# A change to a kernel

A Trainium2 kernel in raw Bass. Each change is traced through the code before it is run; then its result is given, and at the end why.

## The inputs

The reference program's inputs, by name, type and shape:

~~~text
x: float32 [12500, 256]
src: int32 [200000]
dst: int32 [200000]
L0_gnn_eps: float32 [1]
L0_gnn_W1: float32 [256, 512]
L0_gnn_b1: float32 [512]
L0_gnn_W2: float32 [512, 256]
L0_gnn_b2: float32 [256]
L0_gnn_gamma: float32 [256]
L0_gnn_beta: float32 [256]
L0_ffn_gate_w: float32 [256, 8]
L0_ffn_gate_b: float32 [8]
L0_ffn_w1: float32 [8, 256, 1024]
L0_ffn_b1: float32 [8, 1024]
L0_ffn_w2: float32 [8, 1024, 256]
L0_ffn_b2: float32 [8, 256]
~~~

## The kernel

This version passes the check below. Parts that the changes do not touch are left out, as marked.

~~~python
from contextlib import ExitStack
import numpy as np
import concourse.bass as bass
from concourse import mybir
ALU = mybir.AluOpType
ACT = mybir.ActivationFunctionType
AX = mybir.AxisListType
RMAX = bass.bass_isa.ReduceOp.max
F32 = mybir.dt.float32
F16 = mybir.dt.float16
I32 = mybir.dt.int32
P = 128
N = 12500
D = 256
NE = 200000
NX = 8
F = 1024
CAP = -(-5 * N // (4 * NX))
DK = D // P
H1 = 2 * D
H1C = H1 // P
FC = F // P
QT = 4
QN = QT * P
NQ = -(-N // QN)
NB = NQ * QT
ET = -(-NE // P)
EFULL = NE // P
ETAIL = NE - EFULL * P
GT = 8
RG = 4
NG = -(-ET // (GT * RG)) * RG
EP = NG * GT
PAD_DST = NB * P - QN + 255
SLOTS = QN * -(-CAP // QN)
SG = SLOTS // QN
ROW = D + 12
R5 = 5
X_SCALE, W_SCALE, MID_SCALE = 2.0 ** 10, 2.0 ** 8, 2.0 ** 4
EPS = 1e-5
SKIP = float(1 << 24)
assert NQ % R5 == 0 and NG % RG == 0 and D == 2 * P and PAD_DST >= N
def walk(engine, stages, count, ring):
    def step(s):
        for stage, lag in stages:
            if 0 <= s - lag < count:
                stage(s - lag, (s - lag) % ring, (s - lag) // ring)
# ... lines 48 to 55 left out
def wait_count(engine, sem, value, register, step=1):
    if isinstance(value, int):
        engine.wait_ge(sem, value)
    else:
        engine.wait_ge(sem, register)
        engine.reg_add(register, register, step)
def counter(engine, name, start):
    register = engine.alloc_register(name)
    engine.reg_mov(register, start)
    return register
def at(q, n=1):
    return bass.ds(q * n, n)
def kernel_program(nc, x, src, dst, src_tail, dst_tail, eps, W1, b1, W2, b2, gamma, beta, gate_w, gate_b,
                   w1, xb1, w2, xb2, out):
    table = nc.dram_tensor("table", (NB * P, 2 * D), F16, kind="Internal").ap()
    buf = nc.dram_tensor("slot_rows", (NX * SLOTS, ROW), F32, kind="Internal").ap()
    with ExitStack() as whole:
        def keep(name, shape, dt):
            return whole.enter_context(nc.sbuf_tensor(name, shape, dt))
# ... lines 75 to 79 left out
        with ExitStack() as gnn:
            def hold(name, shape, dt):
                return gnn.enter_context(nc.sbuf_tensor(name, shape, dt))
# ... lines 83 to 86 left out
            with ExitStack() as edges:
                def lend(name, shape, dt):
                    return edges.enter_context(nc.sbuf_tensor(name, shape, dt))
# ... lines 90 to 104 left out
def stage_norm(nc, x, src, dst, src_tail, dst_tail, eps, W1, b1, W2, b2, gamma, beta, table,
               ident, epsc, nodes, src_all, dst_all, ctl, base, iota, W1s, W2s, b1s, b2s, gam, bet):
    with ExitStack() as ctx:
        def sb(name, shape, dt):
            return ctx.enter_context(nc.sbuf_tensor(name, shape, dt))
        def sem(name):
            return ctx.enter_context(nc.semaphore(name))
# ... lines 112 to 138 left out
        with nc.Block() as block:
            @block.sync
            def _(sp):
                def load(q, j, rnd):
                    if not (isinstance(rnd, int) and rnd == 0):
                        sp.wait_ge(s_lo, q - R5 + 1)
                        sp.wait_ge(s_term, q - R5 + 1)
                    if isinstance(q, int) and q == NQ - 1:
                        sp.dma_start(xin[:, j, 0, :], x[q * QN:q * QN + P, :]).then_inc(s_x[j], 16)
                        sp.dma_start(xin[0:N - q * QN - P, j, 1, :], x[q * QN + P:N, :]).then_inc(s_x[j], 16)
                    else:
                        sp.dma_start(xin[:, j, :, :],
                                     x[at(q, QN), :].rearrange("(t p) d -> p t d", p=P)).then_inc(s_x[j], 16)
                def store(q, j, rnd):
                    sp.wait_ge(s_lo, q + 1)
                    sp.dma_start(table[at(q, QN), :].rearrange("(t p) d -> p t d", p=P),
                                 pair[:, j, :, :]).then_inc(s_tab[j], 16)
                sp.dma_start(epsb[:, :], eps.unsqueeze(0).broadcast_to((P, 1))).then_inc(s_eps, 16)
                for q in range(2):
                    load(q, q, 0)
# ... lines 159 to 164 left out
                sp.dma_start(src_all[0:ETAIL, EFULL:EFULL + 1], src_tail).then_inc(s_src, 16)
                with sp.Fori(1, NQ // R5 - 1) as it:
                    for j in range(R5):
                        store(it * R5 + j - R5, j, it - 1)
                        load(it * R5 + j, j, it)
                for q in range(NQ - R5, NQ):
                    store(q - R5, q % R5, q // R5 - 1)
# ... lines 172 to 178 left out
            def _(pool):
# ... lines 180 to 184 left out
                nc.gpsimd.memset(ident[:, :], 0.0).then_inc(s_id, 1)
                nc.gpsimd.iota(base[:, :], pattern=[[P, NB]], base=0, channel_multiplier=0,
                               allow_small_or_imprecise_dtypes=True).then_inc(s_const, 1)
                nc.gpsimd.iota(iota[:, :], pattern=[[1, P]], base=0, channel_multiplier=0,
                               allow_small_or_imprecise_dtypes=True).then_inc(s_const, 1)
                pool.wait_ge(s_id, 1)
                nc.gpsimd.affine_select(out=ident[:, :], in_=ident[:, :], compare_op=ALU.not_equal, fill=1.0,
                                        base=0, pattern=[[-1, P]], channel_multiplier=1).then_inc(s_id, 1)
                def term(q, j, rnd):
                    wait_count(pool, s_xn, q + 1, normed)
                    nc.gpsimd.tensor_tensor(nodes[:, at(q), :].rearrange("p a b -> p (a b)"),
                                            xin[:, j, :, :].rearrange("p t d -> p (t d)"),
                                            selfs[:, 0:1].broadcast_to((P, QT * D)), ALU.mult).then_inc(s_term, 1)
                def extremes(q, j, rnd):
                    if isinstance(q, int) and q == R5 - 1:
                        pool.wait_ge(s_ext, 3)
                        nc.gpsimd.partition_all_reduce(allx[:, :, :].rearrange("p a g -> p (a g)"),
                                                       ext[:, :, :].rearrange("p a g -> p (a g)"), P,
                                                       RMAX).then_inc(s_all, 1)
# ... lines 204 to 215 left out
                def std(q, j, rnd):
                    act.wait_ge(s_var, q + 1)
                    nc.scalar.activation(sd[:, j, :], mv[:, j, :, 1], ACT.Sqrt, scale=1.0 / X_SCALE**2,
                                         bias=epsl[:, 0:1]).then_inc(s_std, 1)
                def parts(q, j, rnd):
                    act.wait_ge(s_rst, q * 2 + 2)
                    for t in range(QT):
                        ins = nc.scalar.activation(xin[:, j, t, :], xin[:, j, t, :], ACT.Identity,
                                                   bias=off[:, j, t:t + 1], scale=rsl[:, j, t:t + 1])
                    ins.then_inc(s_xn, 1)
                    if not (isinstance(rnd, int) and rnd == 0):
                        act.wait_ge(s_tab[j], rnd * 16)
                    act.wait_ge(s_xn, q + 1)
                    nc.scalar.activation(pair[:, j, :, 0:D], xin[:, j, :, :], ACT.Identity).then_inc(s_hi, 1)
# ... lines 230 to 233 left out
            def _(dve):
# ... lines 235 to 238 left out
                def stat(q, j, rnd):
                    if isinstance(q, int) and q == NQ - 1:
                        dve.wait_ge(s_x[j], 16 * rnd + 32)
                    else:
                        dve.wait_ge(s_x[j], rnd * 16 + 16)
                    for t in range(QT):
                        ins = nc.vector.bn_stats(st[:, j, t, :], xin[:, j, t, :])
                    ins.then_inc(s_stat, 1)
                    wait_count(dve, s_stat, q + 1, stat_seen)
                    for t in range(QT):
                        ins = nc.vector.bn_aggr(mv[:, j, t, :], st[:, j, t, :])
                    ins.then_inc(s_var, 1)
                def norm(q, j, rnd):
                    dve.wait_ge(s_std, q + 1)
                    nc.vector.reciprocal(rsl[:, j, :], sd[:, j, :]).then_inc(s_rst, 1)
                    dve.wait_ge(s_rst, q * 2 + 1)
                    nc.vector.scalar_tensor_tensor(out=off[:, j, :], in0=mv[:, j, :, 0], scalar=-1.0,
                                                   in1=rsl[:, j, :], op0=ALU.mult, op1=ALU.mult).then_inc(s_rst, 1)
                def low(q, j, rnd):
                    dve.wait_ge(s_hi, q + 1)
                    nc.vector.tensor_tensor(pair[:, j, :, D:2 * D], xin[:, j, :, :], pair[:, j, :, 0:D],
                                            ALU.subtract).then_inc(s_lo, 1)
                def ranges(q, j, rnd):
                    if not isinstance(q, int):
                        return
                    if q == 3:
                        dve.wait_ge(s_dst, 32)
                        nc.vector.tensor_copy(dst_all[:, :], dsti[:, :]).then_inc(s_rng, 1)
                        dve.wait_ge(s_rng, 1)
                        by_group = dst_all[:, :].rearrange("p (g t) -> p g t", t=GT)
                        nc.vector.tensor_reduce(low_of[:, :], by_group, AX.X, ALU.min).then_inc(s_ext, 1)
                        nc.vector.tensor_reduce(ext[:, 1, :], by_group, AX.X, ALU.max).then_inc(s_ext, 1)
                        dve.wait_ge(s_ext, 2)
                        nc.vector.tensor_scalar(ext[:, 0, :], low_of[:, :], -1.0, None, ALU.mult).then_inc(s_ext, 1)
                    if q == NQ - R5:
                        link = [1]
                        def then(ins):
                            link[0] += 1
                            ins.then_inc(s_rng, 1)
                            dve.wait_ge(s_rng, link[0])
                        dve.wait_ge(s_all, 1)
                        nc.vector.tensor_scalar(blki[:, 0, :], allx[:, 0, :], -1.0, None, ALU.mult).then_inc(s_rng, 1)
                        nc.vector.tensor_copy(blki[:, 1, :], allx[:, 1, :]).then_inc(s_rng, 1)
                        link[0] += 2
                        dve.wait_ge(s_rng, link[0])
                        then(nc.vector.tensor_scalar(blks[:, :, :], blki[:, :, :], 7, None, ALU.arith_shift_right))
                        then(nc.vector.memset(sfx[:, :, :], float(NB)))
                        then(nc.vector.tensor_copy(sfx[:, 0, 0:NG - 1], blks[:, 0, 1:NG]))
                        for k in range(8):
                            then(nc.vector.tensor_tensor(sfx[:, (k + 1) % 2, 0:NG], sfx[:, k % 2, 0:NG],
                                                         sfx[:, k % 2, 1 << k:(1 << k) + NG], ALU.min))
                        then(nc.vector.tensor_copy(sfi[:, :], sfx[:, 0, 0:NG]))
                        then(nc.vector.tensor_scalar(sfs[:, :], sfi[:, :], 2, None, ALU.arith_shift_right))
                        then(nc.vector.tensor_scalar(packed[:, 0, :], blks[:, 1, :], 128.0, 128.0, ALU.mult, ALU.add))
                        then(nc.vector.scalar_tensor_tensor(out=packed[:, 1, :], in0=sfs[:, :], scalar=16384.0,
                                                            in1=packed[:, 0, :], op0=ALU.mult, op1=ALU.add))
                        nc.vector.tensor_tensor(ctl[:, 0:NG], packed[:, 1, :], blks[:, 0, :], ALU.add)
                walk(dve, [(stat, 0), (norm, 1), (low, 2), (ranges, 0)], NQ, R5)
def stage_edges(nc, table, buf, ident, nodes, src_all, dst_all, ctl, base, iota, stats, W1s, W2s, b1s, b2s):
    with ExitStack() as ctx:
        def sb(name, shape, dt):
            return ctx.enter_context(nc.sbuf_tensor(name, shape, dt))
        def psum(name, shape, dt):
            return ctx.enter_context(nc.psum_tensor(name, shape, dt))
        def sem(name):
            return ctx.enter_context(nc.semaphore(name))
        HR = 4
        LAG = 2
        LAST = P * -(-(N - (NQ - 1) * QN) // P)
        ZR = 8
        got = sb("e_got", [P, RG, GT, 2 * D], F16)
        idx = sb("e_idx", [P, RG, GT], I32)
        hot = sb("e_hot", [P, HR, GT, P], F16)
        hrow = sb("e_hrow", [P, QT, D], F32)
        hT = sb("e_hT", [P, DK, QN], F32)
        mid = sb("e_mid", [P, H1C, QN], F32)
        zero = sb("e_zero", [P, ZR * ROW], F32)
        sums = psum("e_sums", [P, HR, 2 * D], F32)
        turned = psum("e_turned", [P, DK, QN], F32)
        up = psum("e_up", [P, 2, QN], F32)
        s_flush = sem("e_flush")
        s_free, s_zero, s_zeroed = sem("e_free"), sem("e_zero_s"), sem("e_zeroed")
        s_idx = [sem(f"e_idx{h}") for h in range(2)]
        s_got = [sem(f"e_got{r}") for r in range(RG)]
        s_hot, s_sum, s_add = sem("e_hot_s"), sem("e_sum"), sem("e_add")
        s_hrow, s_turn, s_hT, s_up, s_mid, s_down, s_h2 = (
            sem("e_hrow_s"), sem("e_turn"), sem("e_hT_s"), sem("e_up_s"), sem("e_mid_s"), sem("e_down_s"),
            sem("e_h2"))
        blocks_of = nodes[:, :, :].rearrange("p q (t d) -> p (q t) d", d=D)
        with nc.Block() as block:
            @block.sync
            def _(sp):
                ZERO = NX * SLOTS // (P * ZR)
                def indices(n, h):
                    sp.dma_start(idx[:, 2 * h:2 * h + 2, :],
                                 src_all[:, at(n * 2 + h, 2 * GT)]).then_inc(s_idx[h], 16)
                def next_indices(it):
                    for h in range(2):
                        for r in range(2 * h, 2 * h + 2):
                            sp.wait_ge(s_got[r], it * (16 * GT) + 16 * GT)
                        indices(it + 1, h)
                for h in range(2):
                    indices(0, h)
                sp.wait_ge(s_zero, 1)
                with sp.Fori(0, ZERO) as it:
                    next_indices(it)
                    sp.dma_start(buf[at(it, P * ZR), :].rearrange("(p r) d -> p (r d)", p=P),
                                 zero[:, :]).then_inc(s_zeroed, 16)
                with sp.Fori(ZERO, NG // RG - 1) as it:
                    next_indices(it)
                sp.wait_ge(s_zeroed, 16 * ZERO)
            @block.gpsimd
            def _(pool):
                free = counter(pool, "free", 1)
                have = [counter(pool, f"have{h}", 16) for h in range(2)]
                nc.gpsimd.memset(zero[:, :], 0.0).then_inc(s_zero, 1)
                with pool.Fori(0, NG // RG):
                    for r in range(RG):
                        if r % 2 == 0:
                            pool.wait_ge(s_idx[r // 2], have[r // 2])
                            pool.reg_add(have[r // 2], have[r // 2], 16)
                        pool.wait_ge(s_free, free)
                        pool.reg_add(free, free, 1)
                        for t in range(GT):
                            pool.indirect_dma_start(
                                got[:, r, t, :], None, table,
                                bass.IndirectOffsetOnAxis(ap=idx[:, r, t:t + 1], axis=0)).then_inc(s_got[r], 16)
            @block.tensor
            def _(pe):
                turn = pe.alloc_register("turn")
                done = pe.alloc_register("done")
                pe.reg_mov(turn, 1)
                made = pe.alloc_register("made")
                pe.reg_mov(done, 0)
                pe.reg_mov(made, 0)
                pe.sem_inc(s_free, RG)
                pe.sem_inc(s_turn, 1)
                def transposes(q):
                    pe.wait_ge(s_hrow, q + 1)
                    for k in range(DK):
                        for t in range(QT):
                            ins = nc.tensor.transpose(turned[:, k, t * P:(t + 1) * P],
                                                      hrow[:, t, k * P:(k + 1) * P], ident[:, :])
                    ins.then_inc(s_turn, 1)
# ... lines 383 to 398 left out
                def quad(number):
                    return nc.s_assert_within(number, 0, NQ - 1,
                                              skip_runtime_bounds_check_because="stage_norm packs it")
                first, end, whole = (pe.alloc_register(n) for n in ("first", "end", "whole"))
                def load_word(number):
                    return pe.value_load(ctl[0:1, number], min_val=0, max_val=1 << 20)
                def unpack(word):
                    pe.reg_mov(first, pe.snap(word % 128))
                    pe.reg_mov(end, pe.snap((word // 128) % 128))
                    pe.reg_mov(whole, pe.snap(word // 16384))
                unpack(load_word(at(0)))
                with pe.Fori(0, NG // RG) as it:
                    for r in range(RG):
                        with pe.Fori(first, end):
                            place = pe.snap(turn) % HR
                            pe.wait_ge(s_got[r], it * (16 * GT) + 16 * GT)
                            pe.wait_ge(s_hot, turn)
                            pe.wait_ge(s_add, turn)
                            pe.reg_add(turn, turn, 1)
                            for t in range(GT):
                                for part in range(2):
                                    ins = nc.tensor.matmul(sums[:, place, 0:D], hot[:, place, t, :],
                                                           got[:, r, t, part * D:(part + 1) * D],
                                                           start=(t == 0 and part == 0),
                                                           stop=(t == GT - 1 and part == 1))
                            ins.then_inc(s_sum, 1)
                        word = load_word(at(it * RG + (r + 1)))
                        pe.wait_ge(s_sum, pe.snap(pe.snap(turn) + 1))
                        pe.sem_inc(s_free, 1)
                        with pe.If(pe.snap(done) < pe.snap(whole)):
# ... lines 429 to 437 left out
            def _(act):
                def mlp(q, width=QN):
                    act.wait_ge(s_turn, q + 2)
                    nc.scalar.activation(hT[:, :, 0:width], turned[:, :, 0:width], ACT.Identity).then_inc(s_hT, 1)
                    for c in range(H1C):
                        act.wait_ge(s_up, q * H1C + c + 1)
                        nc.scalar.activation(mid[:, c, 0:width], up[:, c % 2, 0:width], ACT.Relu,
                                             bias=b1s[:, c:c + 1]).then_inc(s_mid, 1)
                    act.wait_ge(s_down, q + 1)
                    for c in range(DK):
                        nc.scalar.activation(
                            nodes[:, at(q), c * QN:c * QN + width].rearrange("p a b -> p (a b)"), up[:, c, 0:width],
                            ACT.Identity, bias=b2s[:, c:c + 1]).then_inc(s_h2, 1)
                with act.Fori(0, NQ - 1) as q:
                    mlp(q)
                mlp(NQ - 1, LAST)
            @block.vector
            def _(dve):
                turn = dve.alloc_register("turn")
                done = dve.alloc_register("done")
                last = dve.alloc_register("last")
                older = dve.alloc_register("older")
                flushed = dve.alloc_register("flushed")
                dve.reg_mov(turn, 1)
                dve.reg_mov(done, 0)
                measured = dve.alloc_register("measured")
                dve.reg_mov(last, 0)
                dve.reg_mov(older, 0)
                dve.reg_mov(measured, 0)
                dve.reg_mov(flushed, 1)
                nc.vector.memset(sums[:, :, 0:D], 0.0).then_inc(s_sum, LAG)
                dve.wait_ge(s_sum, LAG)
                dve.sem_inc(s_add, 1)
                def place_of(back):
                    return dve.snap(dve.snap(turn) + (HR - back)) % HR
                def add_sums(back, b):
                    place = dve.snap(place_of(back))
                    row = blocks_of[:, b, :].rearrange("p a d -> p (a d)")
                    return nc.vector.scalar_tensor_tensor(out=row, in0=sums[:, place, 0:D], scalar=1.0 / X_SCALE,
                                                          in1=row, op0=ALU.mult, op1=ALU.add)
                def batch_stats(q, width=QN):
                    dve.wait_ge(s_h2, q * DK + DK)
                    for c in range(DK):
                        nc.vector.bn_stats(stats[:, c, at(q, 6)], nodes[:, at(q), c * QN:c * QN + width].rearrange(
                            "p a b -> p (a b)"))
                def quad(number):
                    return nc.s_assert_within(number, 0, NQ - 1,
                                              skip_runtime_bounds_check_because="stage_norm packs it")
                def block_no(register):
                    return at(nc.s_assert_within(dve.snap(register), 0, NB - 1,
                                                 skip_runtime_bounds_check_because="stage_norm packs it"))
                with dve.Fori(0, NG // RG) as it:
                    for r in range(RG):
                        word = dve.value_load(ctl[0:1, at(it * RG + r)], min_val=0, max_val=1 << 20)
                        first = dve.snap(word % 128)
                        end = dve.snap((word // 128) % 128)
                        whole = dve.snap(word // 16384)
                        with dve.Fori(first, end) as number:
                            place = dve.snap(place_of(0))
                            b, before = block_no(number), block_no(older)
                            nc.vector.scalar_tensor_tensor(
                                out=hot[:, place, :, :],
                                in0=dst_all[:, at(it * RG + r, GT)].unsqueeze(2).broadcast_to((P, GT, P)),
                                scalar=base[:, b], in1=iota[:, :].unsqueeze(1).broadcast_to((P, GT, P)),
                                op0=ALU.subtract, op1=ALU.is_equal).then_inc(s_hot, 1)
                            dve.wait_ge(s_sum, turn)
                            dve.wait_ge(s_add, turn)
                            add_sums(LAG, before).then_inc(s_add, 1)
                            dve.reg_mov(older, last)
                            dve.reg_mov(last, number)
                            dve.reg_add(turn, turn, 1)
                        with dve.If(dve.snap(done) < whole):
                            before, newest = block_no(older), block_no(last)
                            dve.wait_ge(s_sum, dve.snap(dve.snap(turn) + 1))
                            dve.wait_ge(s_add, turn)
                            def then(ins):
                                ins.then_inc(s_flush, 1)
                                dve.wait_ge(s_flush, flushed)
                                dve.reg_add(flushed, flushed, 1)
                            then(add_sums(2, before))
                            then(add_sums(1, newest))
                            nc.vector.memset(sums[:, :, 0:D], 0.0).then_inc(s_flush, 1)
                            open_block = dve.snap(whole * QT)
                            dve.reg_mov(last, open_block)
                            dve.reg_mov(older, open_block)
                            with dve.Fori(done, whole) as number:
                                q = quad(number)
                                dve.wait_ge(s_turn, q + 1)
                                nc.vector.tensor_scalar(hrow[:, :, :].rearrange("p t d -> p (t d)"),
                                                        nodes[:, at(q), :].rearrange("p a b -> p (a b)"),
                                                        1.0, None, ALU.mult).then_inc(s_hrow, 1)
                                with dve.If(number > 1):
                                    batch_stats(quad(dve.snap(measured)))
                                    dve.reg_add(measured, measured, 1)
                            dve.wait_ge(s_flush, flushed)
                            dve.reg_add(flushed, flushed, 1)
                        dve.reg_mov(done, whole)
                batch_stats(NQ - 2)
                batch_stats(NQ - 1, N - (NQ - 1) * QN)
def load_expert(sp, nc, w1, xb1, w2, w1f, w2f, b1f, e, signal):
    sp.dma_start(w1f[:, :, :], w1[at(e), :, :].rearrange("a (k p) f -> p (a k) f", p=P)).then_inc(signal, 16)
    sp.dma_start(w2f[:, :, :], w2[at(e), :, :].rearrange("a (k p) d -> p (a k) d", p=P)).then_inc(signal, 16)
    with nc.allow_non_contiguous_dma(reason="small vector"):
        sp.dma_start(b1f[:, :], xb1[at(e), :].rearrange("a (c p) -> p (a c)", p=P)).then_inc(signal, 16)
def stage_route(nc, x, gate_w, gate_b, buf, out, ident, epsc, nodes, stats, gam, bet, w1, xb1, w2, w1f, w2f, b1f):
    with ExitStack() as ctx:
        def sb(name, shape, dt):
            return ctx.enter_context(nc.sbuf_tensor(name, shape, dt))
        def psum(name, shape, dt):
            return ctx.enter_context(nc.psum_tensor(name, shape, dt))
        def sem(name):
            return ctx.enter_context(nc.semaphore(name))
# ... lines 550 to 575 left out
        best = sb("r_best", [P, QT], F32)
        hot = sb("r_hot", [P, QT, NX], F16)
        more = sb("r_more", [P, NX], F32)
        seen = sb("r_seen", [P, R5, NX], F16)
# ... lines 580 to 598 left out
        s_hbn, s_turn, s_x2, s_var, s_std, s_rstd, s_xn, s_back, s_xT, s_logit = (
            sem("r_hbn_s"), sem("r_turn"), sem("r_x2_s"), sem("r_var"), sem("r_std"), sem("r_rstd"), sem("r_xn_s"),
            sem("r_back_s"), sem("r_xT_s"), sem("r_logit_s"))
        s_stat, s_hotv, s_hot, s_count, s_slotv, s_slot, s_node = (
            sem("r_stat"), sem("r_hotv"), sem("r_hot_s"), sem("r_count_s"), sem("r_slotv"), sem("r_slot_s"),
            sem("r_node_s"))
        with nc.Block() as block:
            @block.sync
            def _(sp):
                sp.dma_start(gw[:, :, :], gate_w.rearrange("(k p) e -> p k e", p=P)).then_inc(s_gw, 16)
                sp.dma_start(gb[:, :], gate_b.unsqueeze(0).broadcast_to((P, NX))).then_inc(s_gw, 16)
                def load(q, j, rnd):
                    if not (isinstance(rnd, int) and rnd == 0):
                        sp.wait_ge(s_x2, q - R5 + 1)
                    if isinstance(q, int) and q == NQ - 1:
                        sp.dma_start(xin[:, j, 0, :], x[q * QN:q * QN + P, :]).then_inc(s_x[j], 16)
                        sp.dma_start(xin[0:N - q * QN - P, j, 1, :], x[q * QN + P:N, :]).then_inc(s_x[j], 16)
                    else:
                        sp.dma_start(xin[:, j, :, :],
                                     x[at(q, QN), :].rearrange("(t p) d -> p t d", p=P)).then_inc(s_x[j], 16)
                def store(q, j, rnd):
                    sp.wait_ge(s_x2, q + 1)
                    if isinstance(q, int) and q == NQ - 1:
                        sp.dma_start(out[q * QN:q * QN + P, :], row[:, j, 0, 0:D]).then_inc(s_out[j], 16)
                        sp.dma_start(out[q * QN + P:N, :], row[0:N - q * QN - P, j, 1, 0:D]).then_inc(s_out[j], 16)
                    else:
                        sp.dma_start(out[at(q, QN), :].rearrange("(t p) d -> p t d", p=P),
                                     row[:, j, :, 0:D]).then_inc(s_out[j], 16)
                walk(sp, [(load, 0), (store, 3)], NQ, R5)
# ... lines 628 to 632 left out
            def _(pool):
                ready = counter(pool, "r_ready", R5 + 1)
                nc.gpsimd.memset(row[:, :, :, D + 3:D + 4], 0.0).then_inc(s_rows, 1)
                nc.gpsimd.memset(seen[:, :, :], 0.0).then_inc(s_const, 1)
                nc.gpsimd.iota(rev[:, :], pattern=[[-1, NX]], base=NX, channel_multiplier=0,
                               allow_small_or_imprecise_dtypes=True).then_inc(s_const, 1)
                nc.gpsimd.iota(node1[:, :], pattern=[[P, NB]], base=1, channel_multiplier=1,
                               allow_small_or_imprecise_dtypes=True).then_inc(s_const, 1)
                nc.gpsimd.memset(ones[:, :], 1.0).then_inc(s_ones, 1)
                pool.wait_ge(s_ones, 1)
                nc.gpsimd.affine_select(out=tri[:, :], in_=ones[:, :], compare_op=ALU.is_ge, fill=0.0,
                                        base=0, pattern=[[1, P]], channel_multiplier=-1).then_inc(s_tri, 1)
                bound = pool.to_reg(NX * SLOTS - 1)
                def scatter(q, j, rnd):
                    wait_count(pool, s_slot, q + 1, ready)
                    for t in range(QT):
                        pool.indirect_dma_start(
                            buf, bass.IndirectOffsetOnAxis(ap=slots[:, j, t:t + 1], axis=0), row[:, j, t, :], None,
                            bounds_check=bound, oob_is_err=False).then_inc(s_scat[j], 16)
                pool.wait_ge(s_rows, 1)
# ... lines 653 to 656 left out
            def _(pe):
                def turn(q, j, rnd):
                    pe.wait_ge(s_hbn, q + 1)
                    if not (isinstance(q, int) and q == 0):
                        pe.wait_ge(s_x2, q)
                    for t in range(QT):
                        for k in range(DK):
                            ins = nc.tensor.transpose(turned[:, t, k * P:(k + 1) * P],
                                                      hbn[:, k, t * P:(t + 1) * P], ident[:, :])
                    ins.then_inc(s_turn, 1)
                def turn_back(q, j, rnd):
                    pe.wait_ge(s_xn, q + 1)
                    if not (isinstance(q, int) and q == 0):
                        pe.wait_ge(s_xlo, q)
                    for k in range(DK):
                        for t in range(QT):
                            ins = nc.tensor.transpose(back[:, k, t * P:(t + 1) * P],
                                                      xn[:, t, k * P:(k + 1) * P], ident[:, :])
                    ins.then_inc(s_back, 1)
                def gate(q, j, rnd):
                    pe.wait_ge(s_xlo, q + 1)
                    if not (isinstance(q, int) and q == 0):
                        pe.wait_ge(s_hot, q)
                    for t in range(QT):
                        passes = [(x, w, k) for k in range(DK) for x, w in ((xTh, gwh), (xTh, gwl), (xTl, gwh))]
                        for n, (x, w, k) in enumerate(passes):
                            ins = nc.tensor.matmul(logit[:, t, :], x[:, k, t * P:(t + 1) * P], w[:, k, :],
                                                   start=(n == 0), stop=(n == len(passes) - 1))
                    ins.then_inc(s_logit, 1)
                def counts(q, j, rnd):
                    pe.wait_ge(s_hot, q + 1)
                    if not (isinstance(q, int) and q == 0):
                        pe.wait_ge(s_slot, q)
                    nc.tensor.matmul(count[:, :, :], tri[:, :], hot[:, :, :], start=True, stop=False)
                    nc.tensor.matmul(count[:, :, :], ones[:, :], seen[:, j, :].unsqueeze(1).broadcast_to((P, QT, NX)),
                                     start=False, stop=False)
                    for t in range(QT - 1):
                        ins = nc.tensor.matmul(count[:, t + 1:QT, :], ones[:, :],
                                               hot[:, t, :].unsqueeze(1).broadcast_to((P, QT - 1 - t, NX)),
                                               start=False, stop=(t == QT - 2))
                    ins.then_inc(s_count, 1)
# ... lines 698 to 707 left out
                def norm(q, j, rnd):
                    if not (isinstance(q, int) and q == 0):
                        act.wait_ge(s_turn, q)
                    for k in range(DK):
                        ins = nc.scalar.activation(
                            hbn[:, k, :], nodes[:, at(q), k * QN:(k + 1) * QN].rearrange("p a b -> p (a b)"),
                            ACT.Identity, bias=shift[:, k:k + 1], scale=scale[:, k:k + 1])
                    ins.then_inc(s_hbn, 1)
                def rows(q, j, rnd):
                    act.wait_ge(s_rstd, q * 2 + 2)
                    if not (isinstance(q, int) and q == 0):
                        act.wait_ge(s_back, q)
                    for t in range(QT):
                        ins = nc.scalar.activation(xn[:, t, :], row[:, j, t, 0:D], ACT.Identity,
                                                   bias=row[:, j, t, D + 1:D + 2], scale=row[:, j, t, D:D + 1])
                    ins.then_inc(s_xn, 1)
                def std(q, j, rnd):
                    act.wait_ge(s_var, q + 1)
                    nc.scalar.activation(sd[:, j, :], mv[:, j, :, 1], ACT.Sqrt, bias=epsc[:, 0:1]).then_inc(s_std, 1)
                def columns(q, j, rnd):
                    act.wait_ge(s_back, q + 1)
                    if not (isinstance(q, int) and q == 0):
                        act.wait_ge(s_logit, q)
                    nc.scalar.activation(xTh[:, :, :], back[:, :, :], ACT.Identity, scale=X_SCALE).then_inc(s_xT, 1)
                walk(act, [(columns, 3), (rows, 2), (norm, 0), (std, 1)], NQ, R5)
            @block.vector
            def _(dve):
# ... lines 735 to 743 left out
                dve.wait_ge(s_node, 3)
                nc.vector.tensor_tensor(shift[:, :], bet[:, :], ms[:, :], ALU.subtract).then_inc(s_bn, 1)
                dve.wait_ge(s_gwh, 1)
                nc.vector.scalar_tensor_tensor(out=gwl[:, :, :], in0=gw[:, :, :], scalar=W_SCALE, in1=gwh[:, :, :],
                                               op0=ALU.mult, op1=ALU.subtract).then_inc(s_gwl, 1)
                dve.wait_ge(s_gw, 32)
                dve.wait_ge(s_const, 3)
# ... lines 751 to 777 left out
                def low_columns(q, j, rnd):
                    dve.wait_ge(s_xT, q + 1)
                    nc.vector.scalar_tensor_tensor(out=xTl[:, :, :], in0=back[:, :, :], scalar=X_SCALE,
                                                   in1=xTh[:, :, :], op0=ALU.mult, op1=ALU.subtract
                                                   ).then_inc(s_xlo, 1)
                def norm(q, j, rnd):
                    dve.wait_ge(s_std, q + 1)
                    nc.vector.reciprocal(row[:, j, :, D], sd[:, j, :]).then_inc(s_rstd, 1)
                    dve.wait_ge(s_rstd, q * 2 + 1)
                    nc.vector.scalar_tensor_tensor(out=row[:, j, :, D + 1], in0=mv[:, j, :, 0], scalar=-1.0,
                                                   in1=row[:, j, :, D], op0=ALU.mult, op1=ALU.mult
                                                   ).then_inc(s_rstd, 1)
                PICK, PLACE = 7, 6
                def picked(q, k, ins=None):
                    if ins is None:
                        dve.wait_ge(s_hotv, q * PICK + k)
                    else:
                        ins.then_inc(s_hotv, 1)
                def placed(q, k, ins=None):
                    if ins is None:
                        dve.wait_ge(s_slotv, q * PLACE + k)
                    else:
                        ins.then_inc(s_slotv, 1)
                def route(q, j, rnd):
# ... lines 802 to 807 left out
                    if before:
                        dve.wait_ge(s_count, q)
                        dve.wait_ge(s_hot, q)
                        placed(p, 1, nc.vector.tensor_tensor(mine[:, :, :], count[:, :, :], hot[:, :, :], ALU.mult))
                    picked(q, 1)
# ... lines 813 to 847 left out
                    nc.vector.tensor_tensor(seen[:, (j + 1) % R5, :], seen[:, j, :], more[:, :],
                                            ALU.add).then_inc(s_hot, 1)
                def last_slots(p, i):
                    dve.wait_ge(s_count, p + 1)
                    dve.wait_ge(s_hot, p + 1)
                    placed(p, 1, nc.vector.tensor_tensor(mine[:, :, :], count[:, :, :], hot[:, :, :], ALU.mult))
                    placed(p, 1)
# ... lines 855 to 867 left out
def stage_experts(nc, buf, w1, xb1, w2, xb2, out, ident, w1f, w2f, b1f):
    with ExitStack() as ctx:
        def sb(name, shape, dt):
            return ctx.enter_context(nc.sbuf_tensor(name, shape, dt))
        def psum(name, shape, dt):
            return ctx.enter_context(nc.psum_tensor(name, shape, dt))
        def sem(name):
            return ctx.enter_context(nc.semaphore(name))
        NS = NX * SG
        R8 = 2 * SG
        RR = 4
        RW = R8
        MB = 4
# ... lines 881 to 918 left out
        def expert(j, rnd):
            return rnd * 2 + j // SG
# ... lines 921 to 923 left out
            def take(s, j, rnd):
                if j == 0:
                    engine.reg_mov(word, engine.value_load(words[0:1, at(rnd)], min_val=0, max_val=1023))
# ... lines 927 to 941 left out
        with nc.Block() as block:
            @block.sync
            def _(sp):
                def weights(s, j, rnd):
                    e = expert(j, rnd)
                    if j % SG or (isinstance(s, int) and e + 1 >= NX):
                        return
                    if isinstance(s, int) and e == 0:
                        sp.wait_ge(s_split, 1)
                    else:
                        sp.wait_ge(s_res, e * SG)
                    fetch(e + 1, (j // SG + 1) % 2)
                def fetch(e, h):
                    load_expert(sp, nc, w1, xb1, w2, w1f, w2f, b1f, e, s_w)
                    bias(e, h)
                def bias(e, h):
                    sp.dma_start(b2s[:, h, :], xb2[at(e), :].broadcast_to((P, D))).then_inc(s_w, 16)
                def load(s, j, rnd):
                    if not (isinstance(s, int) and s < RW):
                        sp.wait_ge(s_res, s - RW + 1)
                    sp.dma_start(row[:, j, :, :],
                                 buf[at(s, QN), :].rearrange("(t p) d -> p t d", p=P)).then_inc(s_row[j], 16)
                with nc.allow_non_contiguous_dma(reason="one word of the first slot of each tile"):
                    sp.dma_start(first_row[:, :, :], buf.rearrange("(e g n) d -> n e g d", g=SG * QT, n=P)[0:1, :, :, D + 2]
# ... lines 966 to 969 left out
            def _(pool):
# ... lines 971 to 974 left out
                def low_hidden(s, j, rnd):
                    def work():
                        if not (isinstance(s, int) and s < 2):
                            pool.wait_ge(s_down, s - 1)
                        for c in range(FC):
                            pool.wait_ge(s_mid, s * FC + c + 1)
                            nc.gpsimd.tensor_tensor(midl[:, j % 2, c, :], midf[:, c % MB, :], midh[:, j % 2, c, :],
                                                    ALU.subtract).then_inc(s_mlo, 1)
                    def skip():
                        if not (isinstance(s, int) and s == 0):
                            pool.wait_ge(s_mlo, s * FC)
                        pool.sem_inc(s_mlo, FC)
                    branch(lows, j, work, skip)
                def scatter(s, j, rnd):
                    r = j % RR
                    wait_count(pool, s_res, s + 1, ready)
                    for t in range(QT):
                        pool.indirect_dma_start(
                            out, bass.IndirectOffsetOnAxis(ap=nodei[:, j, t:t + 1], axis=0),
                            res[:, r, t, :], None, bounds_check=bound, oob_is_err=False).then_inc(s_scat[j], 16)
                nc.gpsimd.memset(res[:, :, :, :], 0.0).then_inc(s_zero, 1)
                walk(pool, [(take, 0), (low_hidden, 1), (scatter, 3)], NS, R8)
# ... lines 997 to 999 left out
            def _(pe):
                take, branch = tile_counts(pe)
                ups = pe.alloc_register("ups_word")
                downs = pe.alloc_register("downs_word")
                def turn(s, j, rnd):
                    pe.wait_ge(s_xn, s + 1)
                    if not (isinstance(s, int) and s == 0):
                        pe.wait_ge(s_xlo, s)
                    for k in range(DK):
                        for t in range(QT):
                            ins = nc.tensor.transpose(turned[:, k, t * P:(t + 1) * P],
                                                      xn[:, t, k * P:(k + 1) * P], ident[:, :])
                    ins.then_inc(s_turn, 1)
# ... lines 1013 to 1027 left out
                    def skip():
                        if not (isinstance(s, int) and s == 0):
                            pe.wait_ge(s_up, s * FC)
                        pe.sem_inc(s_up, FC)
# ... lines 1032 to 1034 left out
                    def work(tiles):
                        pe.wait_ge(s_mlo, s * FC + FC)
                        if not (isinstance(s, int) and s == 0):
                            pe.wait_ge(s_yv, s * 7 - 6)
                        for t in range(tiles):
                            rows = slice(t * P, (t + 1) * P)
                            passes = [(m, w, k) for k in range(FC)
                                      for m, w in ((midh, w2h), (midh, w2l), (midl, w2h))]
                            for n, (m, w, k) in enumerate(passes):
                                ins = nc.tensor.matmul(down[:, t, :], m[:, j % 2, k, rows], w[:, h, k, :],
                                                       start=(n == 0), stop=(n == len(passes) - 1))
                        ins.then_inc(s_down, 1)
                    def skip():
                        if not (isinstance(s, int) and s == 0):
                            pe.wait_ge(s_down, s)
                        pe.sem_inc(s_down, 1)
# ... lines 1051 to 1056 left out
                def columns(s, j, rnd):
                    act.wait_ge(s_turn, s + 1)
                    if not (isinstance(s, int) and s < 2):
                        act.wait_ge(s_up, s * FC - FC)
                    nc.scalar.activation(xTh[:, j % 2, :, :], turned[:, :, :], ACT.Identity,
                                         scale=X_SCALE).then_inc(s_xT, 1)
                def expo(s, j, rnd):
                    act.wait_ge(s_row[j], rnd * 16 + 16)
                    if not (isinstance(s, int) and s == 0):
                        act.wait_ge(s_meta, s * 3)
                    nc.scalar.activation(ex[:, :, :], row[:, j, :, D + 4:ROW], ACT.Exp).then_inc(s_exp, 1)
                def hidden(s, j, rnd):
                    h = j // SG
                    def work():
                        if not (isinstance(s, int) and s < 2):
                            act.wait_ge(s_down, s - 1)
                        act.wait_ge(s_split, expert(j, rnd) + 1)
                        for c in range(FC):
                            act.wait_ge(s_up, s * FC + c + 1)
                            if not (isinstance(s, int) and s == 0 and c < MB):
                                act.wait_ge(s_mlo, s * FC + c + 1 - MB)
                            for m in (midf[:, c % MB, :], midh[:, j % 2, c, :]):
                                ins = nc.scalar.activation(m, up[:, c % MB, :], ACT.Relu, bias=b1s[:, h, c:c + 1],
                                                           scale=MID_SCALE / (X_SCALE * W_SCALE))
                            ins.then_inc(s_mid, 1)
                    def skip():
                        if not (isinstance(s, int) and s == 0):
                            act.wait_ge(s_mid, s * FC)
                        act.sem_inc(s_mid, FC)
                    branch(mids, j, work, skip)
                def split(s, j, rnd):
                    e = expert(j, rnd) + 1
                    if j % SG or (isinstance(s, int) and e >= NX):
                        return
                    if not (isinstance(s, int) and e == 1):
                        act.wait_ge(s_down, (e - 1) * SG)
                    high_weights(e, (j // SG + 1) % 2)
                def high_weights(e, h):
                    if not (isinstance(e, int) and e == 0):
                        act.wait_ge(s_w, e * 64 + 16)
                    nc.scalar.activation(w1h[:, h, :, :], w1f[:, :, :], ACT.Identity, scale=W_SCALE)
                    nc.scalar.activation(w2h[:, h, :, :], w2f[:, :, :], ACT.Identity, scale=W_SCALE
                                         ).then_inc(s_whi, 1)
# ... lines 1100 to 1102 left out
            def _(dve):
                dve.wait_ge(s_first, 16)
                nc.vector.tensor_scalar(taken[:, :, :], first_row[:, :, :], 0.5, None, ALU.is_gt).then_inc(s_tiles, 1)
                dve.wait_ge(s_tiles, 1)
                nc.vector.tensor_reduce(tiles[:, :, :].rearrange("p a b -> p (a b)"), taken[:, :, :], AX.X,
# ... lines 1108 to 1113 left out
                def norm(s, j, rnd):
                    dve.wait_ge(s_row[j], rnd * 16 + 16)
                    if not (isinstance(s, int) and s == 0):
                        dve.wait_ge(s_turn, s)
                    for t in range(QT):
                        ins = nc.vector.tensor_scalar(xn[:, t, :], row[:, j, t, 0:D], row[:, j, t, D:D + 1],
                                                      row[:, j, t, D + 1:D + 2], ALU.mult, ALU.add)
                    ins.then_inc(s_xn, 1)
                def split(s, j, rnd):
                    e = expert(j, rnd) + 1
                    if j % SG or (isinstance(s, int) and e >= NX):
                        return
                    low_weights(e, (j // SG + 1) % 2)
                def low_weights(e, h):
                    dve.wait_ge(s_whi, e + 1)
                    nc.vector.tensor_scalar(b1s[:, h, :], b1f[:, :], MID_SCALE, None, ALU.mult)
                    nc.vector.scalar_tensor_tensor(out=w1l[:, h, :, :], in0=w1f[:, :, :], scalar=W_SCALE,
                                                   in1=w1h[:, h, :, :], op0=ALU.mult, op1=ALU.subtract)
                    nc.vector.scalar_tensor_tensor(out=w2l[:, h, :, :], in0=w2f[:, :, :], scalar=W_SCALE,
                                                   in1=w2h[:, h, :, :], op0=ALU.mult, op1=ALU.subtract
                                                   ).then_inc(s_split, 1)
                def low_columns(s, j, rnd):
                    dve.wait_ge(s_xT, s + 1)
                    nc.vector.scalar_tensor_tensor(out=xTl[:, j % 2, :, :], in0=turned[:, :, :], scalar=X_SCALE,
                                                   in1=xTh[:, j % 2, :, :], op0=ALU.mult, op1=ALU.subtract
                                                   ).then_inc(s_xlo, 1)
                def meta(s, j, rnd):
                    dve.wait_ge(s_exp, s + 1)
                    if not (isinstance(s, int) and s < RW):
                        dve.wait_ge(s_scat[j], rnd * (16 * QT))
                    nc.vector.tensor_reduce(tot[:, :], ex[:, :, :], AX.X, ALU.add).then_inc(s_meta, 1)
                    nc.vector.tensor_scalar(gone[:, :], row[:, j, :, D + 2], 0.5, SKIP, ALU.is_lt,
                                            ALU.mult).then_inc(s_meta, 1)
                    dve.wait_ge(s_meta, s * 3 + 2)
                    nc.vector.reciprocal(prob[:, j, :], tot[:, :])
                    nc.vector.scalar_tensor_tensor(out=nodei[:, j, :], in0=row[:, j, :, D + 2], scalar=-1.0,
                                                   in1=gone[:, :], op0=ALU.add, op1=ALU.add).then_inc(s_meta, 1)
# ... lines 1151 to 1153 left out
                    def then(k, ins):
                        ins.then_inc(s_yv, 1)
                        dve.wait_ge(s_yv, s * 7 + k)
# ... lines 1157 to 1174 left out
                    def skip():
                        if not isinstance(s, int):
                            dve.reg_add(guard_seen, guard_seen, 7)
                        if not (isinstance(s, int) and s == 0):
                            dve.wait_ge(s_yv, s * 7)
                            dve.wait_ge(s_res, s)
                        dve.sem_inc(s_yv, 7)
                        dve.sem_inc(s_res, 1)
                    branch(ends, j, work, skip)
                def first_weights(s, j, rnd):
                    if isinstance(s, int) and s == 0:
                        low_weights(0, 0)
                dve.wait_ge(s_zero, 1)
                walk(dve, [(take, 0), (norm, 0), (meta, 0), (first_weights, 0), (split, 4), (finish, 3), (low_columns, 0)], NS, R8)
def kernel(x, src, dst, L0_gnn_eps, L0_gnn_W1, L0_gnn_b1, L0_gnn_W2, L0_gnn_b2, L0_gnn_gamma, L0_gnn_beta,
# ... lines 1190 to 1192 left out
    def edge_tiles(a):
        a = np.asarray(a)
        return np.ascontiguousarray(a[:EFULL * P].reshape(EFULL, P).T), np.ascontiguousarray(a[EFULL * P:, None])
# ... lines 1196 to 1204 left out
    ins, aps = {}, {}
    for name, a in arrays.items():
        a = np.ascontiguousarray(a)
        ins[f"in_{name}"] = a
        aps[name] = nc.dram_tensor(f"in_{name}", a.shape, mybir.dt.from_np(a.dtype), kind="ExternalInput").ap()
    out = nc.dram_tensor("out", (N, D), F32, kind="ExternalOutput").ap()
# ... lines 1211 to 1213 left out
~~~

## The check

Each version is built for the chip and then run in the instruction-level simulator with its race detector on. The run must end, and the outputs must be finite and agree with the reference within bounds. A version can fail by a data race, a semaphore race, a deadlock, NaN or inf, wrong values, a read of memory that it has not written, or a refusal by the build. The simulator fills memory that was never written with NaN and refuses most reads of bytes that still belong to an earlier tile.

## Change 1, to the kernel above

~~~diff
--- before.py
+++ after.py
@@ -313,10 +313,12 @@
         hT = sb("e_hT", [P, DK, QN], F32)
         mid = sb("e_mid", [P, H1C, QN], F32)
         zero = sb("e_zero", [P, ZR * ROW], F32)
+        rel = sb("e_rel", [P, HR, GT], F32)
         sums = psum("e_sums", [P, HR, 2 * D], F32)
         turned = psum("e_turned", [P, DK, QN], F32)
         up = psum("e_up", [P, 2, QN], F32)
         s_flush = sem("e_flush")
+        s_rel = sem("e_rel_s")
         s_free, s_zero, s_zeroed = sem("e_free"), sem("e_zero_s"), sem("e_zeroed")
         s_idx = [sem(f"e_idx{h}") for h in range(2)]
         s_got = [sem(f"e_got{r}") for r in range(RG)]
@@ -495,11 +497,13 @@
                         with dve.Fori(first, end) as number:
                             place = dve.snap(place_of(0))
                             b, before = block_no(number), block_no(older)
-                            nc.vector.scalar_tensor_tensor(
-                                out=hot[:, place, :, :],
-                                in0=dst_all[:, at(it * RG + r, GT)].unsqueeze(2).broadcast_to((P, GT, P)),
-                                scalar=base[:, b], in1=iota[:, :].unsqueeze(1).broadcast_to((P, GT, P)),
-                                op0=ALU.subtract, op1=ALU.is_equal).then_inc(s_hot, 1)
+                            nc.vector.tensor_scalar(rel[:, place, :], dst_all[:, at(it * RG + r, GT)], base[:, b], None,
+                                                    ALU.subtract).then_inc(s_rel, 1)
+                            dve.wait_ge(s_rel, turn)
+                            for t in range(GT):
+                                ins = nc.vector.tensor_scalar(hot[:, place, t, :], iota[:, :], rel[:, place, t:t + 1], None,
+                                                              ALU.is_equal)
+                            ins.then_inc(s_hot, 1)
                             dve.wait_ge(s_sum, turn)
                             dve.wait_ge(s_add, turn)
                             add_sums(LAG, before).then_inc(s_add, 1)
~~~

### Trace

1. The hunks, in order.
- Hunk 1a adds SBUF tensor `rel`, [P, HR, GT] F32 = 4*8*4 = 128 bytes per partition, named "e_rel".
- Hunk 1b adds semaphore `s_rel`, named "e_rel_s".
- Hunk 2a removes the single `scalar_tensor_tensor` that wrote `hot[:, place, :, :]` from `dst_all`, `base[:, b]` and a broadcast `iota`, with its `then_inc(s_hot, 1)`.
- Hunk 2b adds a `tensor_scalar` writing `rel[:, place, :]` = `dst_all[...]` - `base[:, b]`, incrementing `s_rel`.
- Hunk 2c adds `dve.wait_ge(s_rel, turn)`.
- Hunk 2d adds eight `tensor_scalar` writes of `hot[:, place, t, :]`, the last one incrementing `s_hot`.

2. Space. Could 128 more bytes overflow? The `stage_edges` tensors are got 32768, idx 128, hot 8192, hrow 4096, hT 4096, mid 8192 and zero 8576, in sum 66048. `nodes` holds 25*1024*4 = 102400. ET = 1563 and NG = 49*4 = 196, so EP = 1568, and src_all with dst_all take about 12544. Weights, ident, base, iota, ctl and stats, with inferred shapes, add roughly 11.6 KB. That is about 192.6 KB. If `w1f`, `w2f` and `b1f` are alive as well, 16416 more gives about 209056 bytes. The Trainium skill's SBUF page gives about 208 KiB usable, which is 212992. The inferred sum leaves about 3900 bytes, and `rel` needs 128. The declarations in `kernel_program` are left out, so this is an estimate, but the growth is one 128-byte unit. No PSUM is added.

3. Shapes of the first new instruction. `place` is a scalar index: `hot[:, place, :, :]` used to match a [P, GT, P] input, so a scalar register index drops its dimension. Hence `rel[:, place, :]` is [P, 8]. `dst_all[:, at(it * RG + r, GT)]` covers (it*4+r)*8 for 8 columns, also [P, 8]. For it = 0, r = 0 the columns are 0..7. For it = 20, r = 1 they are 648..655. For it = 48, r = 3 they are 1560..1567, the last eight of 1568. `base[:, b]` with `b` = `bass.ds(block, 1)` is [P, 1], a valid per-partition scalar. The argument order (out, in, scalar, None, op) is that of `tensor_scalar(ext[:, 0, :], low_of[:, :], -1.0, None, ALU.mult)`.

4. Shapes of the eight comparisons. `hot[:, place, t, :]` is [P, 128], `iota[:, :]` is [P, 128] and `rel[:, place, t:t + 1]` is [P, 1] F32. There is one pointer scalar, so no dtype conflict between two of them can arise. All operands lie in SBUF, and the F16 output is no PSUM write. For t = 7 the scalar is column 7 of 8, inside the row.

5. Values. The old form gave (dst - base) == iota for each (t, lane). The new form gives iota == rel[t], where rel[t] = dst - base. Equality is symmetric. Is anything lost by storing rel? The largest dst is PAD_DST = 100*128 - 512 + 255 = 12543, and bases are multiples of 128 up to 12672. The differences are integers far below 2^24, so F32 `rel` is exact. Taking lane 3 with dst 389 and base 384: rel = 5, and hot gets 1.0 only at column 5. The one-hot matrix is unchanged.

6. Counts of `s_rel`. `turn` starts at 1 by `dve.reg_mov(turn, 1)` and rises once per trip by `dve.reg_add(turn, turn, 1)`, at the end of the trip. Trip 1: s_rel becomes 1, the wait asks for 1. Trip 2: 2 against 2. Trip 500: 500 against 500. Does a group with an empty range disturb it? The increment and the add stand in the same trip, so neither executes without the other. Does the flush under `dve.If` touch `turn`? Its lines use `turn` only in waits and places. The last trip T has s_rel = T and wait T. All T increments are needed for the value T, and DVE is the only incrementer, so no other increment can satisfy it early.

7. Read after write on `rel`. The Trainium skill's VectorE page warns that a [P,1] result used as the next instruction's scalar is read stale without a semaphore. Here the producer increments `s_rel` on completion, and `dve.wait_ge(s_rel, turn)` stands before the first reader. The readers name the slot just written, because `place` was snapped once for the trip. No never-written byte is read: all eight columns of the slot are written in one instruction.

8. Reuse of a `rel` slot. Trip i writes slot i % 4, last read in trip i-4. Is the earlier read finished? Trip i-1 executed `dve.wait_ge(s_sum, turn)` with i-1. s_sum gets 2 from the memset and 1 per PE trip, so i-1 means PE trip i-3 is done. PE waited for `s_hot` >= i-3, which follows the readers of trips i-4 and i-3. For trip 5 that is s_sum >= 4, PE trip 2 done and s_hot >= 2, after trip 1's reads. The overwrite is ordered.

9. Reuse of a `hot` slot. The eight writes of trip i replace data that PE trip i-4 read. The same s_sum >= i-1 puts PE trip i-3 behind, and matmuls complete in program order, as the Trainium skill's TensorE page states. So trip i-4 has finished reading. The new writes sit at the place of the removed one, and no wait went with it.

10. Is one `s_hot` increment enough for eight writes? PE does `pe.wait_ge(s_hot, turn)` and then reads `hot[:, place, t, :]` for t = 0..7. The increment is on t = 7. The VectorE queue is strict FIFO, and the VectorE page says the next operation starts only after the pipeline empties, while warning that this is no fence for a dependent read on the same engine. The eight writes cover disjoint rows and none reads another's output, so that warning concerns only `rel`, already waited on. The last write's completion on that datapath follows the seven earlier ones. s_hot still rises exactly once per trip.

11. Neighbours. Following the comparisons, DVE waits for `s_sum` and `s_add` as before, and `add_sums` touches `sums` and `nodes`, neither of them new. Could the added wait close a cycle? It depends only on the DVE instruction just issued, whose inputs `dst_all`, `base` and `iota` are ready from the prior stage. PE needs s_hot = i, and DVE supplies it before waiting on s_sum = i, satisfied by PE trip i-2. There is no cycle.

12. Engine rules. None of the new instructions has two SBUF tensor inputs, and every vector operand here starts at partition 0, so the quadrant hang does not apply. A two-port mode may delay GpSimd descriptor generation, but the lock is held per instruction, so it costs time only. Register use grows by the addresses of `rel` and the t-offsets of `hot`, all from the already snapped `place`; the printed lines show no limit being reached.

13. Weighing. Nothing found fails on any schedule. The riskiest new access is the scalar read `rel[:, place, t:t + 1]` right behind its writer, and `dve.wait_ge(s_rel, turn)` closes it. Remaining doubt lies in the unseen allocations and the builder's handling of more dynamic operands. The forecast is a pass.

Verdict before the run: it passes the check (chance of passing: 90 in 100).

### Result

The version passed the check. It also gave the right result on a Trainium2 chip.

## Why change 1 passed

A near version failed with a data race:

~~~text
RaceCondition: Single-core race (core 0)
WRITE(e_rel) without proper synchronization with prior op READ(e_rel) which is DVE instruction #301, but this WRITE is only synchronized with DVE instructions through #300.
Prior Instruction I-1998 : DVE TensorScalarPtr out=[dt.float16@e_hot_set:R[DVE_tmp_1996][[4096, 128], [1, 128]]] in=[dt.float16@iota_set:[[128, 128], [1, 128]], dt.float32@e_rel_set:[[8, 128], [1, 1]]] op0=AluOpType.is_equal reverse0=False op1=AluOpType.bypass reverse1=False apply_transpose=False is_tensor_scalar_addr=False is_scalar_tensor_tensor=False is_tensor_tensor_scan=False negate_second_output=False 
[cut]
~~~

From that version to this one:

~~~diff
--- before.py
+++ after.py
@@ -314,5 +314,5 @@
         mid = sb("e_mid", [P, H1C, QN], F32)
         zero = sb("e_zero", [P, ZR * ROW], F32)
-        rel = sb("e_rel", [P, GT], F32)
+        rel = sb("e_rel", [P, HR, GT], F32)
         sums = psum("e_sums", [P, HR, 2 * D], F32)
         turned = psum("e_turned", [P, DK, QN], F32)
@@ -498,9 +498,9 @@
                             place = dve.snap(place_of(0))
                             b, before = block_no(number), block_no(older)
-                            nc.vector.tensor_scalar(rel[:, :], dst_all[:, at(it * RG + r, GT)], base[:, b], None,
+                            nc.vector.tensor_scalar(rel[:, place, :], dst_all[:, at(it * RG + r, GT)], base[:, b], None,
                                                     ALU.subtract).then_inc(s_rel, 1)
                             dve.wait_ge(s_rel, turn)
                             for t in range(GT):
-                                ins = nc.vector.tensor_scalar(hot[:, place, t, :], iota[:, :], rel[:, t:t + 1], None,
+                                ins = nc.vector.tensor_scalar(hot[:, place, t, :], iota[:, :], rel[:, place, t:t + 1], None,
                                                               ALU.is_equal)
                             ins.then_inc(s_hot, 1)
~~~

The weak spot is reuse of `rel`. `rel = sb("e_rel", [P, HR, GT], F32)` gives four slots, indexed by `place`, so trip i overwrites what trip i-4 read. Trip i-1 has already passed `dve.wait_ge(s_add, turn)`. `s_add` starts at 1 and each `add_sums(LAG, before).then_inc(s_add, 1)` adds 1, so value i-1 means the add of trip i-2 has completed. That add stands behind the comparisons of trip i-2 on the same queue, so reads up to trip i-2 are covered. `dve.wait_ge(s_sum, turn)` covers trip i-4 separately, through PE trip i-3 and its `s_hot` wait.

Trip i-1's own comparisons are not covered. Of trip i-1's own DVE work, its waits cover only the write of `rel`, through `dve.wait_ge(s_rel, turn)`; the later `dve.wait_ge(s_add, turn)` reaches only trip i-2. With `rel` as [P, GT], the next trip's write meets those reads. The message says so: the WRITE is synchronized through #300 while READ(e_rel) is #301, likely the `rel` write and the t = 0 comparison. The deciding rule is the checker's: a later DVE write needs proper synchronization, such as a wait or an explicit drain, with the earlier DVE read. It comes from the message. The counts come from the code.

The read after write in one trip is closed by `dve.wait_ge(s_rel, turn)`, which the VectorE page calls for.

The trace in hindsight. The forecast was right. Step 8 decided it: trip 5 follows `s_sum` >= 4, PE trip 2 and `s_hot` >= 2, so trip 1's reads are over. The recount agrees. It left out the shorter path through `s_add`, which reaches trip i-2.

Step 10 is false in "the next operation starts only after the pipeline empties": the VectorE page adds that a next op that is not held starts earlier. Its conclusion about the single `s_hot` increment stands on queue order, and the checker accepted it. Step 11 lists `iota` among the inputs of the instruction that the new wait follows; that instruction reads only `dst_all` and `base`, and `iota` is read by the comparisons, which leaves the conclusion unchanged.

Step 13 ranked the scalar read as riskiest. The near run failed on slot reuse, which step 8 had closed. Step 2 rested on left-out allocations and inferred shapes. The build settles that space and the register operands sufficed.

To carry over. When a vector instruction is split through a small intermediate buffer inside a loop, check the next overwrite as well as the first read: find which earlier trip's reads the engine's waits have covered, and compare that distance with the number of slots.
